# Setup statistics in `st0` on the Vector engine: scratch used for the reciprocal of the transformed-feature norm

A Trainium2 kernel in raw Bass, reviewed for correctness before it was run.

## The reference

~~~python
import numpy as np
import jax
import jax.numpy as jnp
def _softmax(x, axis=-1):
    return jax.nn.softmax(x, axis=axis)
def _gelu(x):
    return jax.nn.gelu(x, approximate=True)
def _silu(x):
    return jax.nn.silu(x)
def _sigmoid(x):
    return jax.nn.sigmoid(x)
def _layernorm(x, axis=-1, eps=1e-05):
    m = jnp.mean(x, axis=axis, keepdims=True)
    v = jnp.var(x, axis=axis, keepdims=True)
    return (x - m) / jnp.sqrt(v + eps)
def _scatter_add(tgt, idx, src, axis=0):
    return tgt.at[idx].add(src)
def _segment_sum(src, seg, n):
    return jax.ops.segment_sum(src, seg, n)
kernel_name = 'mk_adj_resnorm_d2_adj_r2_3b35c4'
def setup_inputs(seed: int=0):
    np.random.seed(seed)
    _w = jnp.asarray
    def _rec_inputs():
        import jax
        import jax.numpy as jnp
        _gk = jax.random.key(seed)
        x = -6.503e-05 + 0.07158 * jax.random.normal(jax.random.fold_in(_gk, 1), (8192, 128), jnp.float32)
        _a = jax.random.bernoulli(jax.random.fold_in(_gk, 2), 0.000244141, (8192, 8192))
        _a = jnp.logical_or(_a, jnp.eye(8192, dtype=bool))
        _af = _a.astype(jnp.float32)
        _af = _af / jnp.maximum(_af.sum(-1, keepdims=True), 1.0)
        adj = _af
        return (x, adj)
    x, adj = _rec_inputs()
    def _L0_gnn_setup():
        import jax, jax.numpy as jnp
        import numpy as np
        EPS = 1e-05
        MIN_NORM = 1e-15
        def _norm(x):
            return jnp.maximum(jnp.linalg.norm(x, axis=-1, keepdims=True), MIN_NORM)
        def _artanh(x):
            return jnp.arctanh(jnp.clip(x, -1.0 + EPS, 1.0 - EPS))
        def expmap0(u):
            un = _norm(u)
            return jnp.tanh(un) * u / un
        def logmap0(y):
            yn = _norm(y)
            return _artanh(yn) * y / yn
        def mobius_matvec(W, x):
            mx = x @ W
            xn = _norm(x)
            mxn = _norm(mx)
            res = jnp.tanh(mxn / xn * _artanh(xn)) * mx / mxn
            zero = jnp.all(mx == 0.0, axis=-1, keepdims=True)
            return jnp.where(zero, 0.0, res)
        def mobius_scalar_mul(r, x):
            xn = _norm(x)
            return jnp.tanh(r * _artanh(xn)) * x / xn
        def _clamp_abs(x, eps=1e-10):
            return jnp.where(x >= 0.0, jnp.maximum(x, eps), jnp.minimum(x, -eps))
        key = jax.random.key(seed)
        k1, k2, k3 = jax.random.split(key, 3)
        N, D_IN, D_OUT = (4096, 128, 128)
        AVG_DEG = 64.0
        v = 0.1 * jax.random.normal(k1, (N, D_IN), dtype=jnp.float32)
        X = expmap0(v)
        mask = (jax.random.uniform(k2, (N, N)) < AVG_DEG / N).astype(jnp.float32)
        mask = mask + jnp.eye(N, dtype=jnp.float32)
        A_hat = mask / mask.sum(-1, keepdims=True)
        W = jax.random.uniform(k3, (D_IN, D_OUT), dtype=jnp.float32)
        return {'X': X, 'A_hat': A_hat, 'W': W}
    _L0_gnn_all = _L0_gnn_setup()
    _L0_gnn_in = {k: v for k, v in _L0_gnn_all.items() if k in ('W',)}
    del _L0_gnn_all
    def _L1_gnn_setup():
        import jax, jax.numpy as jnp
        import numpy as np
        IN_DIM = 128
        OUT_DIM = 128
        N = 8192
        key = jax.random.key(seed)
        k_x, k_adj, k_w, k_b = jax.random.split(key, 4)
        x = jax.random.normal(k_x, (N, IN_DIM), dtype=jnp.float32)
        adj = jax.random.uniform(k_adj, (N, N), dtype=jnp.float32)
        bound = 1.0 / np.sqrt(2 * IN_DIM)
        W = jax.random.uniform(k_w, (OUT_DIM, 2 * IN_DIM), dtype=jnp.float32, minval=-bound, maxval=bound)
        b = jax.random.uniform(k_b, (OUT_DIM,), dtype=jnp.float32, minval=-bound, maxval=bound)
        return {'x': x, 'adj': adj, 'W': W, 'b': b}
    _L1_gnn_all = _L1_gnn_setup()
    _L1_gnn_in = {k: v for k, v in _L1_gnn_all.items() if k in ('W', 'b')}
    del _L1_gnn_all
    return {'x': x, 'adj': adj, 'L0_gnn_W': _L0_gnn_in['W'], 'L1_gnn_W': _L1_gnn_in['W'], 'L1_gnn_b': _L1_gnn_in['b']}
def reference(x, adj, L0_gnn_W, L1_gnn_W, L1_gnn_b):
    import jax
    import jax.numpy as jnp
    def _L0_gnn_ref(X, A_hat, W):
        import jax, jax.numpy as jnp
        import numpy as np
        EPS = 1e-05
        MIN_NORM = 1e-15
        def _norm(x):
            return jnp.maximum(jnp.linalg.norm(x, axis=-1, keepdims=True), MIN_NORM)
        def _artanh(x):
            return jnp.arctanh(jnp.clip(x, -1.0 + EPS, 1.0 - EPS))
        def expmap0(u):
            un = _norm(u)
            return jnp.tanh(un) * u / un
        def logmap0(y):
            yn = _norm(y)
            return _artanh(yn) * y / yn
        def mobius_matvec(W, x):
            mx = x @ W
            xn = _norm(x)
            mxn = _norm(mx)
            res = jnp.tanh(mxn / xn * _artanh(xn)) * mx / mxn
            zero = jnp.all(mx == 0.0, axis=-1, keepdims=True)
            return jnp.where(zero, 0.0, res)
        def mobius_scalar_mul(r, x):
            xn = _norm(x)
            return jnp.tanh(r * _artanh(xn)) * x / xn
        def _clamp_abs(x, eps=1e-10):
            return jnp.where(x >= 0.0, jnp.maximum(x, eps), jnp.minimum(x, -eps))
        XW = mobius_matvec(W, X)
        sq = jnp.sum(XW * XW, axis=-1, keepdims=True)
        gamma = 2.0 / jnp.maximum(1.0 - sq, EPS)
        nominator = A_hat @ (gamma * XW)
        denominator = _clamp_abs(A_hat @ (gamma - 1.0))
        two_mean = nominator / denominator
        m = mobius_scalar_mul(0.5, two_mean)
        r = A_hat.sum(-1, keepdims=True)
        AXW = mobius_scalar_mul(r, m)
        return expmap0(jax.nn.relu(logmap0(AXW)))
    def _L1_gnn_ref(x, adj, W, b):
        import jax, jax.numpy as jnp
        import numpy as np
        IN_DIM = 128
        OUT_DIM = 128
        N = 8192
        h_N = jnp.matmul(adj, x)
        h_cat = jnp.concatenate([x, h_N], axis=-1)
        out = jnp.maximum(jnp.einsum('nd,od->no', h_cat, W) + b, 0.0)
        return out
    x = _layernorm(x + _L0_gnn_ref(x, adj, L0_gnn_W), axis=-1)
    x = _layernorm(x + _L1_gnn_ref(x, adj, L1_gnn_W, L1_gnn_b), axis=-1)
    return x
_drawn_inputs = setup_inputs
def setup_inputs(seed=0):
    import zlib
    import numpy as np
    out = dict(_drawn_inputs(seed))
    spreads = {}
    factors = {}
    for name, (base, spread) in spreads.items():
        noise = np.random.default_rng([zlib.crc32(name.encode()), seed]).standard_normal(out[name].shape)
        drawn = base * np.exp(spread * noise) if base else spread * noise
        out[name] = jnp.asarray(drawn.astype(out[name].dtype))
    for name, factor in factors.items():
        out[name] = (out[name] * factor).astype(out[name].dtype)
    return out
~~~

## The kernel before

This version failed with a data race:

~~~text
RaceCondition: Single-core race (core 0)
WRITE(st0) without proper synchronization with prior op READ(st0) which is DVE instruction #63, but this WRITE is only synchronized with DVE instructions through #62.
Prior Instruction I-2990 : DVE TensorTensor wait:S[dve_step]>=59 out=[dt.float32@st0_set+192:[[512, 128], [1, 64]]] in=[dt.float32@st0_set+192:[[512, 128], [1, 64]], dt.float32@st0_set+320:[[512, 128], [1, 64]]] op=AluOpType.mult  update:S[setup_angle]++1
Current Instruction I-2991 : DVE Reciprocal out=[dt.float32@st0_set+320:[[512, 128], [1, 64]]] in=[dt.float32@st0_set+64:[[512, 128], [1, 64]]]  update:S[dve_step]++1
~~~

~~~python
from contextlib import ExitStack
import numpy as np
import concourse.bass as bass
from concourse import mybir
F32 = mybir.dt.float32
F32R = mybir.dt.float32r
BF16 = mybir.dt.bfloat16
ALU = mybir.AluOpType
ACT = mybir.ActivationFunctionType
X_AXIS = mybir.AxisListType.X
P = 128
N = 8192
D = 128
BLOCK = 1024
NB = N // BLOCK
TPB = BLOCK // P
NT = N // P
GT = 2
GROUPS = TPB // GT
BANK = 512
HALVES = BLOCK // BANK
SPLIT_SLOTS = 2
EXT = 4
EPS = 1e-5
MIN_NORM_SQ = 1e-30
DEN_EPS = 1e-10
CLIP = float(np.float32(1.0) - np.float32(EPS))
ATANH_CLIP = float(np.arctanh(np.float64(np.float32(CLIP))))
SERIES_BELOW = 0.25
SERIES = [1.0 / 15, 1.0 / 13, 1.0 / 11, 1.0 / 9, 1.0 / 7, 1.0 / 5, 1.0 / 3]
CHUNK_TILES = BANK // P
CHUNKS = NT // CHUNK_TILES
SETUP_SLICE = 8
def build(nc, adj_t, x, x_t, w0, w1_t, bias, out):
    with ExitStack() as ctx:
        def sb(name, shape, dt=F32):
            return ctx.enter_context(nc.sbuf_tensor(name, shape, dt))
        def ps(name, shape):
            return ctx.enter_context(nc.psum_tensor(name, shape, F32))
        def sem(name):
            return ctx.enter_context(nc.semaphore(name))
        feats = sb("feats", [P, 2, NT, D])
        partial = sb("partial", [P, NB, BLOCK])
        raw = sb("raw", [P, GROUPS, GT, BLOCK])
        a_hi = sb("a_hi", [P, SPLIT_SLOTS, GT, BLOCK], F32R)
        a_lo = sb("a_lo", [P, SPLIT_SLOTS, GT, BLOCK], F32R)
        f_hi = sb("f_hi", [P, SPLIT_SLOTS, 2, GT, D], F32R)
        f_lo = sb("f_lo", [P, SPLIT_SLOTS, 2, GT, D], F32R)
        f_ext = sb("f_ext", [P, SPLIT_SLOTS, GT, P], F32R)
        extras = sb("extras", [P, NT, EXT], F32R)
        sums_t = sb("sums_t", [P, BLOCK])
        ext_t = sb("ext_t", [EXT, BLOCK])
        x_res = sb("x_res", [P, TPB, D])
        big_a = sb("big_a", [P, TPB, D])
        big_b = sb("big_b", [P, TPB, D])
        x1_t = sb("x1_t", [P, BLOCK])
        y_out = sb("y_out", [P, TPB, D])
        w0_sb = sb("w0_sb", [P, D])
        w1_sb = sb("w1_sb", [P, 2, D])
        bias_sb = sb("bias_sb", [1, D])
        ones_row = sb("ones_row", [1, P])
        ident = sb("ident", [P, P])
        zeros = sb("zeros", [P, BANK], BF16)
        ext_rows = sb("ext_rows", [P, TPB, EXT])
        st = sb("st", [P, 16, TPB])
        st0 = sb("st0", [P, 8, NT])
        x_rows = feats[:, 1]
        x_cols = partial[:].rearrange("p a b -> p (a b)")
        p_l0 = ps("p_l0", [P, BLOCK])
        p_ext = ps("p_ext", [P, BLOCK])
        p_l1 = ps("p_l1", [P, BLOCK])
        p_misc = ps("p_misc", [P, BLOCK])
        banks = [t[:, h * BANK:(h + 1) * BANK] for t in (p_l0, p_ext, p_l1, p_misc) for h in range(HALVES)]
        misc_rows = p_misc[:].rearrange("p (t d) -> p t d", d=D)
        ident_zeroed = sem("ident_zeroed")
        ident_ready = sem("ident_ready")
        consts_ready = sem("consts_ready")
        weights_landed = sem("weights_landed")
        x_rows_landed = sem("x_rows_landed")
        x_cols_landed = sem("x_cols_landed")
        mx_ready = sem("mx_ready")
        mx_copied = sem("mx_copied")
        setup_ratio = sem("setup_ratio")
        setup_norms_sq = sem("setup_norms_sq")
        setup_norms = sem("setup_norms")
        setup_log = sem("setup_log")
        setup_angle = sem("setup_angle")
        setup_tanh = sem("setup_tanh")
        feats_ready = sem("feats_ready")
        raw_landed = [sem(f"raw_landed{s}") for s in range(GROUPS)]
        split_slot_free = sem("split_slot_free")
        f_hi_ready = sem("f_hi_ready")
        f_ready = sem("f_ready")
        a_hi_ready = sem("a_hi_ready")
        a_lo_ready = sem("a_lo_ready")
        sums_ready = sem("sums_ready")
        l0_copied = sem("l0_copied")
        ext_copied = sem("ext_copied")
        partial_copied = sem("partial_copied")
        rows_ready = sem("rows_ready")
        ext_read = sem("ext_read")
        mean_norm_sq = sem("mean_norm_sq")
        mean_norm = sem("mean_norm")
        ratio_ready = sem("ratio_ready")
        log_ready = sem("log_ready")
        relu_norm_sq = sem("relu_norm_sq")
        relu_norm = sem("relu_norm")
        relu_tanh = sem("relu_tanh")
        var0_ready = sem("var0_ready")
        std0_ready = sem("std0_ready")
        x1_ready = sem("x1_ready")
        x_res_landed = sem("x_res_landed")
        x1_staged = sem("x1_staged")
        x1t_ready = sem("x1t_ready")
        x1t_copied = sem("x1t_copied")
        hn_copied = sem("hn_copied")
        linear_ready = sem("linear_ready")
        linear_read = sem("linear_read")
        var1_ready = sem("var1_ready")
        std1_ready = sem("std1_ready")
        y_ready = sem("y_ready")
        y_stored = sem("y_stored")
        dve_step = sem("dve_step")
        class Steps:
            def __init__(self, base=0):
                self.base, self.n = base, 0
            def done(self, dve, instruction):
                self.n += 1
                instruction.then_inc(dve_step, 1)
                dve.wait_ge(dve_step, self.base + self.n)
        def wide(stat, width=D):
            return stat.unsqueeze(2).to_broadcast([P, stat.shape[1], width])
        def artanh(dve, steps, c, ratio_out, ratio_sem):
            num, den = ratio_out
            steps.done(dve, nc.vector.tensor_scalar(den, c, -1.0, 1.0, ALU.mult, ALU.add))
            steps.done(dve, nc.vector.reciprocal(den, den))
            steps.done(dve, nc.vector.tensor_scalar(num, c, 1.0, None, ALU.add))
            nc.vector.tensor_tensor(num, num, den, ALU.mult).then_inc(ratio_sem, 1)
        def artanh_end(dve, steps, c, log, t1, t2, result):
            steps.done(dve, nc.vector.tensor_tensor(t1, c, c, ALU.mult))
            steps.done(dve, nc.vector.tensor_scalar(t2, t1, SERIES[0], SERIES[1], ALU.mult, ALU.add))
            for coefficient in SERIES[2:] + [1.0]:
                steps.done(dve, nc.vector.tensor_tensor(t2, t2, t1, ALU.mult))
                steps.done(dve, nc.vector.tensor_scalar(t2, t2, coefficient, None, ALU.add))
            steps.done(dve, nc.vector.tensor_tensor(t2, t2, c, ALU.mult))
            steps.done(dve, nc.vector.tensor_scalar(log, log, 0.5, None, ALU.mult))
            steps.done(dve, nc.vector.tensor_tensor(t2, t2, log, ALU.subtract))
            steps.done(dve, nc.vector.tensor_scalar(t1, c, SERIES_BELOW, None, ALU.is_lt))
            steps.done(dve, nc.vector.tensor_tensor(t2, t2, t1, ALU.mult))
            steps.done(dve, nc.vector.tensor_tensor(result, log, t2, ALU.add))
        def centre(dve, steps, rows, square, mean, var, var_sem):
            steps.done(dve, nc.vector.tensor_reduce(mean, rows, X_AXIS, ALU.add))
            steps.done(dve, nc.vector.tensor_scalar(mean, mean, 1.0 / D, None, ALU.mult))
            steps.done(dve, nc.vector.tensor_tensor(rows, rows, wide(mean), ALU.subtract))
            steps.done(dve, nc.vector.tensor_tensor(square, rows, rows, ALU.mult))
            steps.done(dve, nc.vector.tensor_reduce(var, square, X_AXIS, ALU.add))
            nc.vector.tensor_scalar(var, var, 1.0 / D, EPS, ALU.mult, ALU.add).then_inc(var_sem, 1)
        def down(top, k):
            return k * -1 + top
        def visit_1a(i, j):
            return i * (2 * NB - 2) + j * 2
        def visit_1b(i, j):
            return i * (2 * NB - 2) + j * 2 + 2 * NB
        def visit_2a(j):
            return j * 2 + 2 * NB * NB
        def visit_2b(u, v):
            return u * (u + 1) + v * 2 + 2 * NB * (NB + 1)
        block = ctx.enter_context(nc.Block())
        @block.sync
        def _(sp):
            x_view = x.rearrange("(t p) d -> p t d", p=P)
            sp.dma_start(w0_sb[:], w0).then_inc(weights_landed, 16)
            for c in range(4):
                cols = slice(c * (N // 4), (c + 1) * (N // 4))
                sp.dma_start(x_cols[:, cols], x_t[:, cols]).then_inc(x_cols_landed, 16)
                sp.wait_ge(x_cols_landed, 16 * (c + 1))
            sp.dma_start(x_rows, x_view).then_inc(x_rows_landed, 16)
            sp.dma_start(w1_sb[:], w1_t.rearrange("(c p) o -> p c o", p=P)).then_inc(weights_landed, 16)
            sp.dma_start(bias_sb[:], bias).then_inc(weights_landed, 16)
            def load(i, j, n2):
                for g in range(GROUPS):
                    sp.wait_ge(a_lo_ready, n2 * (TPB // 2) + GT * (g + 1) - TPB)
                    sp.dma_start(raw[:, g], adj_t[i, j, g]).then_inc(raw_landed[g], 16)
            for g in range(GROUPS):
                sp.dma_start(raw[:, g], adj_t[0, 0, g]).then_inc(raw_landed[g], 16)
            with sp.Fori(1, NB) as j:
                load(0, j, visit_1a(0, j))
            with sp.Fori(1, NB) as i:
                with sp.Fori(i, NB) as j:
                    load(i, j, visit_1a(i, j))
                with sp.Fori(0, i) as j:
                    load(i, j, visit_1b(i, j))
            with sp.Fori(0, NB) as j:
                load(0, j, visit_2a(j))
            with sp.Fori(0, NB - 1) as u:
                with sp.Fori(0, u + 1) as v:
                    load(down(NB - 1, u), down(NB - 1, v), visit_2b(u, v))
        @block.gpsimd
        def _(pool):
            nc.gpsimd.memset(ident[:], 0.0).then_inc(ident_zeroed, 1)
            nc.gpsimd.memset(zeros[:], 0.0).then_inc(consts_ready, 1)
            nc.gpsimd.memset(ones_row[:], 1.0).then_inc(consts_ready, 1)
            pool.wait_ge(ident_zeroed, 1)
            nc.gpsimd.affine_select(out=ident[:], in_=ident[:], compare_op=ALU.not_equal, fill=1.0, base=0,
                                    pattern=[[-1, P]], channel_multiplier=1).then_inc(ident_ready, 1)
            x_view = x.rearrange("(b t p) d -> b p t d", p=P, t=TPB)
            pool.dma_start(x_res[:], x_view[0]).then_inc(x_res_landed, 16)
            with pool.Fori(1, NB) as i:
                pool.wait_ge(x1_ready, i)
                pool.dma_start(x_res[:], x_view[i]).then_inc(x_res_landed, 16)
            y_view = out.rearrange("(b t p) d -> b p t d", p=P, t=TPB)
            def stage_x1(i):
                nc.gpsimd.tensor_copy(x_res[:], feats[:, 1, bass.ds(i * TPB, TPB)]).then_inc(x1_staged, 1)
            pool.wait_ge(x1_ready, NB)
            stage_x1(0)
            pool.wait_ge(x1t_ready, 1)
            stage_x1(NB - 1)
            pool.wait_ge(y_ready, 1)
            pool.dma_start(y_view[0], y_out[:]).then_inc(y_stored, 16)
            with pool.Fori(2, NB) as s:
                pool.wait_ge(x1t_ready, s)
                stage_x1(down(NB, s))
                pool.wait_ge(y_ready, s)
                pool.dma_start(y_view[down(NB + 1, s)], y_out[:]).then_inc(y_stored, 16)
            pool.wait_ge(y_ready, NB)
            pool.dma_start(y_view[1], y_out[:]).then_inc(y_stored, 16)
            pool.wait_ge(y_stored, 16 * NB)
        @block.tensor
        def _(pe):
            pe.sem_inc(split_slot_free, SPLIT_SLOTS)
            pe.wait_ge(ident_ready, 1)
            pe.wait_ge(consts_ready, 2)
            pe.wait_ge(weights_landed, 16)
            for c in range(CHUNKS):
                if c % (CHUNKS // 4) == 0:
                    pe.wait_ge(x_cols_landed, 16 * (c // (CHUNKS // 4) + 1))
                if c >= len(banks):
                    pe.wait_ge(mx_copied, c - len(banks) + 1)
                for t in range(CHUNK_TILES):
                    mm = pe.matmul(banks[c % len(banks)][:, t * D:(t + 1) * D],
                                   x_cols[:, (c * CHUNK_TILES + t) * P:(c * CHUNK_TILES + t + 1) * P],
                                   w0_sb[:], start=True, stop=True)
                mm.then_inc(mx_ready, 1)
            def products(acc, stationary, moving, start):
                for h in range(HALVES):
                    mm = pe.matmul(acc[:, h * BANK:(h + 1) * BANK], stationary,
                                   moving[:, h * BANK:(h + 1) * BANK],
                                   start=start, stop=False, skip_group_check=True)
                return mm
            def visit(n2, layer0, layer1, first=False):
                for g in range(GROUPS):
                    s = g % SPLIT_SLOTS
                    group = n2 * (GROUPS // 2) + g
                    pe.wait_ge(f_ready, group * 2 + 2)
                    for t in range(GT):
                        pe.wait_ge(a_lo_ready, group * GT + (t + 1))
                        start = first and g == 0 and t == 0
                        hi, lo = a_hi[:, s, t], a_lo[:, s, t]
                        if layer0:
                            products(p_l0, f_hi[:, s, 0, t], hi, start)
                            products(p_l0, f_hi[:, s, 0, t], lo, False)
                            products(p_l0, f_lo[:, s, 0, t], hi, False)
                            products(p_ext, f_ext[:, s, t], hi, start)
                            mm = products(p_ext, f_ext[:, s, t], lo, False)
                        if layer1:
                            products(p_l1, f_hi[:, s, 1, t], hi, start and not layer0)
                            products(p_l1, f_hi[:, s, 1, t], lo, False)
                            mm = products(p_l1, f_lo[:, s, 1, t], hi, False)
                    mm.then_inc(split_slot_free, 1)
            def open_l1():
                for h in range(HALVES):
                    pe.matmul(p_l1[:, h * BANK:(h + 1) * BANK], zeros[:, 0:P], zeros[:],
                              start=True, stop=False, skip_group_check=True)
            def close():
                pe.matmul(p_l0[:, 0:1], zeros[:, 0:P], zeros[:, 0:1], start=False, stop=False,
                          skip_group_check=True).then_inc(sums_ready, 1)
            def turn_rows(i):
                pe.wait_ge(l0_copied, i + 1)
                pe.wait_ge(ext_copied, i + 1)
                pe.wait_ge(partial_copied, i + 1)
                for t in range(TPB):
                    pe.transpose(misc_rows[:, t], sums_t[:, t * P:(t + 1) * P], ident[:])
                for t in range(TPB):
                    mm = pe.transpose(p_l1[:, t * EXT:(t + 1) * EXT], ext_t[:, t * P:(t + 1) * P],
                                      ident[0:EXT, 0:EXT])
                mm.then_inc(rows_ready, 1)
            pe.wait_ge(mx_copied, CHUNKS)
            visit(0, True, False, first=True)
            with pe.Fori(1, NB) as j:
                visit(visit_1a(0, j), True, False)
            close()
            with pe.Fori(1, NB - 1) as i:
                turn_rows(i - 1)
                visit(visit_1a(i, i), True, False, first=True)
                with pe.Fori(i + 1, NB) as j:
                    visit(visit_1a(i, j), True, False)
                pe.wait_ge(ext_read, i)
                open_l1()
                with pe.Fori(0, i) as j:
                    visit(visit_1b(i, j), True, True)
                close()
            i = NB - 1
            turn_rows(i - 1)
            visit(visit_1a(i, i), True, False, first=True)
            pe.wait_ge(ext_read, i)
            open_l1()
            with pe.Fori(0, i) as j:
                visit(visit_1b(i, j), True, True)
            close()
            def turn_x1(s):
                pe.wait_ge(hn_copied, s + 1)
                pe.wait_ge(x1_staged, s + 1)
                for t in range(TPB):
                    mm = pe.transpose(p_misc[:, t * P:(t + 1) * P], x_res[:, t], ident[:])
                mm.then_inc(x1t_ready, 1)
            def linear(s):
                pe.wait_ge(x1t_copied, s + 1)
                for t in range(TPB):
                    o = misc_rows[:, t]
                    pe.matmul(o, x1_t[:, t * P:(t + 1) * P], w1_sb[:, 0], start=True, stop=False)
                    pe.matmul(o, sums_t[:, t * P:(t + 1) * P], w1_sb[:, 1], start=False, stop=False)
                    mm = pe.matmul(o, ones_row[:], bias_sb[:], start=False, stop=True)
                mm.then_inc(linear_ready, 1)
            turn_rows(NB - 1)
            pe.wait_ge(ext_read, NB)
            pe.wait_ge(weights_landed, 48)
            visit(visit_2a(0), False, True, first=True)
            with pe.Fori(1, NB) as j:
                visit(visit_2a(j), False, True)
            close()
            turn_x1(0)
            visit(visit_2b(0, 0), False, True, first=True)
            linear(0)
            close()
            with pe.Fori(1, NB - 1) as u:
                turn_x1(u)
                visit(visit_2b(u, 0), False, True, first=True)
                linear(u)
                with pe.Fori(1, u + 1) as v:
                    visit(visit_2b(u, v), False, True)
                close()
            turn_x1(NB - 1)
            linear(NB - 1)
        @block.scalar
        def _(act):
            act.wait_ge(x_rows_landed, 16)
            for c in range(CHUNKS):
                act.wait_ge(mx_ready, c + 1)
                nc.scalar.activation(feats[:, 0, c * CHUNK_TILES:(c + 1) * CHUNK_TILES],
                                     banks[c % len(banks)].rearrange("p (t d) -> p t d", d=D),
                                     ACT.Copy).then_inc(mx_copied, 1)
            act.wait_ge(setup_norms_sq, 1)
            nc.scalar.activation(st0[:, 0:2], st0[:, 0:2], ACT.Sqrt).then_inc(setup_norms, 1)
            act.wait_ge(setup_ratio, 1)
            nc.scalar.activation(st0[:, 3], st0[:, 3], ACT.Ln).then_inc(setup_log, 1)
            act.wait_ge(setup_angle, 1)
            nc.scalar.activation(st0[:, 3], st0[:, 3], ACT.Tanh).then_inc(setup_tanh, 1)
            def split(n2, j, g, layer0, layer1, x1_blocks):
                s = g % SPLIT_SLOTS
                group = n2 * (GROUPS // 2) + g
                act.wait_ge(split_slot_free, group + 1)
                tiles = bass.ds(j * TPB + g * GT, GT)
                if layer0 and not layer1:
                    act.wait_ge(feats_ready, j + 1)
                    nc.scalar.activation(f_hi[:, s, 0], feats[:, 0, tiles], ACT.Copy).then_inc(f_hi_ready, 1)
                elif layer1 and not layer0:
                    act.wait_ge(x1_ready, x1_blocks)
                    nc.scalar.activation(f_hi[:, s, 1], feats[:, 1, tiles], ACT.Copy).then_inc(f_hi_ready, 1)
                else:
                    act.wait_ge(x1_ready, x1_blocks)
                    nc.scalar.activation(f_hi[:, s], feats[:, :, tiles], ACT.Copy).then_inc(f_hi_ready, 1)
                act.wait_ge(raw_landed[g], n2 * 8 + 16)
                for t in range(GT):
                    nc.scalar.activation(a_hi[:, s, t], raw[:, g, t], ACT.Copy).then_inc(a_hi_ready, 1)
            def visit(n2, j, layer0, layer1, hooks=(), x1_blocks=None):
                for g in range(GROUPS):
                    split(n2, j, g, layer0, layer1, j + 1 if x1_blocks is None else x1_blocks)
                    if g < len(hooks):
                        hooks[g]()
            def copy_l0(i):
                act.wait_ge(sums_ready, i + 1)
                nc.scalar.activation(sums_t[:], p_l0[:], ACT.Copy).then_inc(l0_copied, 1)
            def post_a(i):
                act.wait_ge(mean_norm_sq, i + 1)
                nc.scalar.activation(st[:, 3], st[:, 3], ACT.Sqrt).then_inc(mean_norm, 1)
            def post_b(i):
                act.wait_ge(ratio_ready, i + 1)
                nc.scalar.activation(st[:, 5], st[:, 5], ACT.Ln).then_inc(log_ready, 1)
                act.wait_ge(relu_norm_sq, i + 1)
                nc.scalar.activation(st[:, 8], st[:, 8], ACT.Sqrt).then_inc(relu_norm, 1)
                act.wait_ge(relu_norm, i + 1)
                nc.scalar.activation(st[:, 9], st[:, 8], ACT.Tanh).then_inc(relu_tanh, 1)
                act.wait_ge(var0_ready, i + 1)
                nc.scalar.activation(st[:, 11], st[:, 11], ACT.Sqrt).then_inc(std0_ready, 1)
            def nothing():
                pass
            with act.Fori(0, NB) as j:
                visit(visit_1a(0, j), j, True, False)
            def first_1(i):
                visit(visit_1a(i, i), i, True, False,
                      [nothing, lambda: copy_l0(i - 1), nothing, lambda: post_a(i - 1)])
            with act.Fori(1, NB - 1) as i:
                first_1(i)
                with act.Fori(i + 1, NB) as j:
                    visit(visit_1a(i, j), j, True, False)
                post_b(i - 1)
                with act.Fori(0, i) as j:
                    visit(visit_1b(i, j), j, True, True)
            i = NB - 1
            first_1(i)
            post_b(i - 1)
            with act.Fori(0, i) as j:
                visit(visit_1b(i, j), j, True, True)
            def copy_x1t(s):
                act.wait_ge(x1t_ready, s + 1)
                nc.scalar.activation(x1_t[:], p_misc[:], ACT.Copy).then_inc(x1t_copied, 1)
            def end_root(s):
                act.wait_ge(var1_ready, s + 1)
                nc.scalar.activation(st[:, 13], st[:, 13], ACT.Sqrt).then_inc(std1_ready, 1)
            visit(visit_2a(0), 0, False, True,
                  [nothing, lambda: copy_l0(NB - 1), nothing, lambda: post_a(NB - 1)])
            post_b(NB - 1)
            with act.Fori(1, NB) as j:
                visit(visit_2a(j), j, False, True)
            visit(visit_2b(0, 0), NB - 1, False, True, [nothing, lambda: copy_x1t(0)])
            with act.Fori(1, NB - 1) as u:
                visit(visit_2b(u, 0), NB - 1, False, True,
                      [lambda: end_root(u - 1), lambda: copy_x1t(u)], x1_blocks=NB)
                with act.Fori(1, u + 1) as v:
                    visit(visit_2b(u, v), down(NB - 1, v), False, True, x1_blocks=NB)
            end_root(NB - 2)
            copy_x1t(NB - 1)
            end_root(NB - 1)
        @block.vector
        def _(dve):
            nc.vector.memset(f_ext[:].bitcast(F32), 0.0)
            setup = Steps()
            x_norm_sq, mx_norm_sq = st0[:, 0], st0[:, 1]
            dve.wait_ge(x_rows_landed, 16)
            slices = NT // SETUP_SLICE
            for c in range(slices):
                tiles = slice(c * SETUP_SLICE, (c + 1) * SETUP_SLICE)
                setup.done(dve, nc.vector.tensor_tensor(big_a[:], x_rows[:, tiles], x_rows[:, tiles], ALU.mult))
                setup.done(dve, nc.vector.tensor_reduce(x_norm_sq[:, tiles], big_a[:], X_AXIS, ALU.add))
            for c in range(slices):
                tiles = slice(c * SETUP_SLICE, (c + 1) * SETUP_SLICE)
                dve.wait_ge(mx_copied, (c + 1) * SETUP_SLICE // CHUNK_TILES)
                mx = feats[:, 0, tiles]
                setup.done(dve, nc.vector.tensor_tensor(big_a[:], mx, mx, ALU.mult))
                setup.done(dve, nc.vector.tensor_reduce(mx_norm_sq[:, tiles], big_a[:], X_AXIS, ALU.add))
            setup.done(dve, nc.vector.tensor_copy(st0[:, 2], mx_norm_sq))
            nc.vector.tensor_scalar(st0[:, 0:2], st0[:, 0:2], MIN_NORM_SQ, None, ALU.max).then_inc(setup_norms_sq, 1)
            dve.wait_ge(setup_norms, 1)
            x_norm, mx_norm = st0[:, 0], st0[:, 1]
            setup.done(dve, nc.vector.tensor_scalar(st0[:, 4], x_norm, CLIP, None, ALU.min))
            artanh(dve, setup, st0[:, 4], (st0[:, 3], st0[:, 5]), setup_ratio)
            dve.wait_ge(setup_log, 1)
            artanh_end(dve, setup, st0[:, 4], st0[:, 3], st0[:, 5], st0[:, 6], st0[:, 3])
            setup.done(dve, nc.vector.reciprocal(st0[:, 5], x_norm))
            setup.done(dve, nc.vector.tensor_tensor(st0[:, 5], st0[:, 5], mx_norm, ALU.mult))
            nc.vector.tensor_tensor(st0[:, 3], st0[:, 3], st0[:, 5], ALU.mult).then_inc(setup_angle, 1)
            setup.done(dve, nc.vector.reciprocal(st0[:, 5], mx_norm))
            dve.wait_ge(setup_tanh, 1)
            scale, sq, gamma, g1 = st0[:, 3], st0[:, 4], st0[:, 6], st0[:, 7]
            setup.done(dve, nc.vector.tensor_tensor(scale, scale, st0[:, 5], ALU.mult))
            setup.done(dve, nc.vector.tensor_tensor(sq, scale, scale, ALU.mult))
            setup.done(dve, nc.vector.tensor_tensor(sq, sq, st0[:, 2], ALU.mult))
            setup.done(dve, nc.vector.tensor_scalar(sq, sq, -1.0, 1.0, ALU.mult, ALU.add))
            setup.done(dve, nc.vector.tensor_scalar(sq, sq, EPS, None, ALU.max))
            setup.done(dve, nc.vector.reciprocal(gamma, sq))
            setup.done(dve, nc.vector.tensor_scalar(gamma, gamma, 2.0, None, ALU.mult))
            setup.done(dve, nc.vector.tensor_tensor(scale, scale, gamma, ALU.mult))
            setup.done(dve, nc.vector.tensor_scalar(g1, gamma, -1.0, None, ALU.add))
            setup.done(dve, nc.vector.tensor_copy(extras[:, :, 0], g1))
            setup.done(dve, nc.vector.tensor_tensor(extras[:, :, 1], g1, extras[:, :, 0].bitcast(F32), ALU.subtract))
            setup.done(dve, nc.vector.tensor_scalar(extras[:, :, 2], g1, 0.0, 1.0, ALU.mult, ALU.add))
            setup.done(dve, nc.vector.tensor_scalar(extras[:, :, 3], g1, 0.0, None, ALU.mult))
            for j in range(NB):
                tiles = slice(j * TPB, (j + 1) * TPB)
                nc.vector.tensor_tensor(feats[:, 0, tiles], feats[:, 0, tiles], wide(scale[:, tiles]),
                                        ALU.mult).then_inc(feats_ready, 1)
            def split(n2, j, g, layer0, layer1):
                s = g % SPLIT_SLOTS
                group = n2 * (GROUPS // 2) + g
                tiles = bass.ds(j * TPB + g * GT, GT)
                dve.wait_ge(f_hi_ready, group + 1)
                which = slice(0 if layer0 else 1, 2 if layer1 else 1)
                for w in range(which.start, which.stop):
                    low = nc.vector.tensor_tensor(f_lo[:, s, w], feats[:, w, tiles],
                                                  f_hi[:, s, w].bitcast(F32), ALU.subtract)
                    if w == which.start:
                        low.then_inc(f_ready, 1 if layer0 else 2)
                if layer0:
                    low = nc.vector.tensor_copy(f_ext[:, s, :, 0:EXT], extras[:, tiles].bitcast(F32))
                    low.then_inc(f_ready, 1)
                for t in range(GT):
                    dve.wait_ge(a_hi_ready, group * GT + (t + 1))
                    nc.vector.tensor_tensor(a_lo[:, s, t], raw[:, g, t], a_hi[:, s, t].bitcast(F32),
                                            ALU.subtract).then_inc(a_lo_ready, 1)
            def visit(n2, j, layer0, layer1, hooks=()):
                for g in range(GROUPS):
                    split(n2, j, g, layer0, layer1)
                    if g < len(hooks):
                        hooks[g]()
            def copy_sums(i, layer1):
                dve.wait_ge(sums_ready, i + 1)
                nc.vector.tensor_copy(ext_t[:], p_ext[0:EXT, :]).then_inc(ext_copied, 1)
                if layer1:
                    nc.vector.tensor_copy(partial[:, i], p_l1[:]).then_inc(partial_copied, 1)
                else:
                    nc.vector.memset(partial[:, i], 0.0).then_inc(partial_copied, 1)
            den, weight, sign, norm, clipped, log, t1, t2, relu_sq, tanh, mean, std = (st[:, c] for c in range(12))
            def post_a(i, steps):
                dve.wait_ge(rows_ready, i + 1)
                nc.vector.tensor_copy(ext_rows[:], p_l1[:, 0:TPB * EXT].rearrange("p (t e) -> p t e", e=EXT))\
                    .then_inc(ext_read, 1)
                dve.wait_ge(ext_read, i + 1)
                steps.done(dve, nc.vector.tensor_tensor(den, ext_rows[:, :, 0], ext_rows[:, :, 1], ALU.add))
                steps.done(dve, nc.vector.tensor_scalar(sign, den, 0.0, None, ALU.is_ge))
                steps.done(dve, nc.vector.tensor_scalar(sign, sign, 2.0, -1.0, ALU.mult, ALU.add))
                steps.done(dve, nc.vector.tensor_tensor(den, den, sign, ALU.mult))
                steps.done(dve, nc.vector.tensor_scalar(den, den, DEN_EPS, None, ALU.max))
                steps.done(dve, nc.vector.tensor_tensor(den, den, sign, ALU.mult))
                steps.done(dve, nc.vector.reciprocal(den, den))
                steps.done(dve, nc.vector.tensor_tensor(big_a[:], misc_rows, wide(den), ALU.mult))
                steps.done(dve, nc.vector.tensor_tensor(big_b[:], big_a[:], big_a[:], ALU.mult))
                steps.done(dve, nc.vector.tensor_reduce(norm, big_b[:], X_AXIS, ALU.add))
                nc.vector.tensor_scalar(norm, norm, MIN_NORM_SQ, None, ALU.max).then_inc(mean_norm_sq, 1)
            def post_b(i, steps):
                dve.wait_ge(mean_norm, i + 1)
                steps.done(dve, nc.vector.tensor_scalar(clipped, norm, CLIP, None, ALU.min))
                artanh(dve, steps, clipped, (log, t1), ratio_ready)
                dve.wait_ge(log_ready, i + 1)
                artanh_end(dve, steps, clipped, log, t1, t2, log)
                r = ext_rows[:, :, 2]
                steps.done(dve, nc.vector.tensor_scalar(sign, r, 0.0, None, ALU.is_ge))
                steps.done(dve, nc.vector.tensor_scalar(sign, sign, 2.0, -1.0, ALU.mult, ALU.add))
                steps.done(dve, nc.vector.tensor_tensor(weight, r, sign, ALU.mult))
                steps.done(dve, nc.vector.tensor_tensor(weight, weight, log, ALU.mult))
                steps.done(dve, nc.vector.tensor_scalar(weight, weight, 0.5, ATANH_CLIP, ALU.mult, ALU.min))
                steps.done(dve, nc.vector.reciprocal(t1, norm))
                steps.done(dve, nc.vector.tensor_tensor(weight, weight, t1, ALU.mult))
                steps.done(dve, nc.vector.tensor_tensor(weight, weight, sign, ALU.mult))
                steps.done(dve, nc.vector.tensor_tensor(big_a[:], big_a[:], wide(weight), ALU.mult))
                steps.done(dve, nc.vector.tensor_scalar(big_a[:], big_a[:], 0.0, None, ALU.max))
                steps.done(dve, nc.vector.tensor_tensor(big_b[:], big_a[:], big_a[:], ALU.mult))
                steps.done(dve, nc.vector.tensor_reduce(relu_sq, big_b[:], X_AXIS, ALU.add))
                nc.vector.tensor_scalar(relu_sq, relu_sq, MIN_NORM_SQ, None, ALU.max).then_inc(relu_norm_sq, 1)
                dve.wait_ge(relu_tanh, i + 1)
                steps.done(dve, nc.vector.reciprocal(t1, relu_sq))
                steps.done(dve, nc.vector.tensor_tensor(tanh, tanh, t1, ALU.mult))
                steps.done(dve, nc.vector.tensor_tensor(big_a[:], big_a[:], wide(tanh), ALU.mult))
                dve.wait_ge(x_res_landed, 16 * i + 16)
                steps.done(dve, nc.vector.tensor_tensor(big_a[:], big_a[:], x_res[:], ALU.add))
                centre(dve, steps, big_a[:], big_b[:], mean, std, var0_ready)
                dve.wait_ge(std0_ready, i + 1)
                steps.done(dve, nc.vector.reciprocal(t1, std))
                nc.vector.tensor_tensor(feats[:, 1, bass.ds(i * TPB, TPB)], big_a[:], wide(t1), ALU.mult)\
                    .then_inc(x1_ready, 1)
            def nothing():
                pass
            with dve.Fori(0, NB) as j:
                visit(visit_1a(0, j), j, True, False)
            POST_STEPS = 56
            def first_1(i, layer1, steps):
                visit(visit_1a(i, i), i, True, False,
                      [nothing, lambda: copy_sums(i - 1, layer1), nothing, lambda: post_a(i - 1, steps)])
            def end_1(i):
                return Steps(setup.n + POST_STEPS * i)
            def check(steps, n):
                assert steps.n == n, (steps.n, n)
            with dve.Fori(1, 2) as i:
                steps = end_1(0)
                first_1(1, False, steps)
                with dve.Fori(2, NB) as j:
                    visit(visit_1a(1, j), j, True, False)
                post_b(0, steps)
                check(steps, POST_STEPS)
                visit(visit_1b(1, 0), 0, True, True)
            with dve.Fori(2, NB - 1) as i:
                steps = end_1(i - 1)
                first_1(i, True, steps)
                with dve.Fori(i + 1, NB) as j:
                    visit(visit_1a(i, j), j, True, False)
                post_b(i - 1, steps)
                with dve.Fori(0, i) as j:
                    visit(visit_1b(i, j), j, True, True)
            i = NB - 1
            steps = end_1(i - 1)
            first_1(i, True, steps)
            post_b(i - 1, steps)
            with dve.Fori(0, i) as j:
                visit(visit_1b(i, j), j, True, True)
            def add_sums(i, s):
                dve.wait_ge(sums_ready, NB + s + 1)
                nc.vector.tensor_tensor(sums_t[:], p_l1[:], partial[:, i], ALU.add).then_inc(hn_copied, 1)
            def end_a(i, s, steps):
                dve.wait_ge(linear_ready, s + 1)
                linear_steps = nc.vector.tensor_scalar(big_a[:], misc_rows, 0.0, None, ALU.max)
                linear_steps.then_inc(linear_read, 1)
                dve.wait_ge(linear_read, s + 1)
                steps.done(dve, nc.vector.tensor_tensor(big_a[:], big_a[:], feats[:, 1, bass.ds(i * TPB, TPB)],
                                                        ALU.add))
                centre(dve, steps, big_a[:], big_b[:], st[:, 12], st[:, 13], var1_ready)
            def end_b(s, steps, wait_store):
                dve.wait_ge(std1_ready, s + 1)
                steps.done(dve, nc.vector.reciprocal(st[:, 14], st[:, 13]))
                if wait_store:
                    dve.wait_ge(y_stored, 16 * s)
                nc.vector.tensor_tensor(y_out[:], big_a[:], wide(st[:, 14]), ALU.mult).then_inc(y_ready, 1)
            END_STEPS = 7
            def end_2(s):
                return Steps(setup.n + POST_STEPS * NB + END_STEPS * s)
            steps = end_1(NB - 1)
            visit(visit_2a(0), 0, False, True,
                  [nothing, lambda: copy_sums(NB - 1, True), nothing, lambda: post_a(NB - 1, steps)])
            post_b(NB - 1, steps)
            with dve.Fori(1, NB) as j:
                visit(visit_2a(j), j, False, True)
            visit(visit_2b(0, 0), NB - 1, False, True, [nothing, lambda: add_sums(0, 0)])
            steps = end_2(0)
            end_a(0, 0, steps)
            with dve.Fori(1, NB - 1) as u:
                steps = end_2(u - 1)
                steps.n = END_STEPS - 1
                visit(visit_2b(u, 0), NB - 1, False, True,
                      [lambda: end_b(u - 1, steps, True), lambda: add_sums(down(NB, u), u)])
                check(steps, END_STEPS)
                steps = end_2(u)
                end_a(down(NB, u), u, steps)
                check(steps, END_STEPS - 1)
                with dve.Fori(1, u + 1) as v:
                    visit(visit_2b(u, v), down(NB - 1, v), False, True)
            steps = end_2(NB - 2)
            steps.n = END_STEPS - 1
            end_b(NB - 2, steps, True)
            add_sums(1, NB - 1)
            steps = end_2(NB - 1)
            end_a(1, NB - 1, steps)
            end_b(NB - 1, steps, True)
def kernel(x, adj, L0_gnn_W, L1_gnn_W, L1_gnn_b):
    import concourse.bacc as bacc
    from concourse.bass_utils import run_bass_kernel_spmd
    x, adj, w0, w1, b = (np.asarray(a) for a in (x, adj, L0_gnn_W, L1_gnn_W, L1_gnn_b))
    adj_t = adj.reshape(NB, BLOCK, NB, GROUPS, GT, P).transpose(0, 2, 3, 5, 4, 1)
    arrays = {
        "adj_t": np.ascontiguousarray(adj_t),
        "x": np.ascontiguousarray(x),
        "x_t": np.ascontiguousarray(x.T),
        "w0": np.ascontiguousarray(w0),
        "w1_t": np.ascontiguousarray(w1.T),
        "bias": np.ascontiguousarray(b.reshape(1, D)),
    }
    nc = bacc.Bacc("TRN2", target_bir_lowering=False, num_devices=1)
    ins = [nc.dram_tensor(n, a.shape, F32, kind="ExternalInput").ap() for n, a in arrays.items()]
    out = nc.dram_tensor("out", (N, D), F32, kind="ExternalOutput").ap()
    build(nc, *ins, out)
    r = run_bass_kernel_spmd(nc, [arrays], core_ids=[0])
    return r.results[0]["out"]
~~~

## The change

The kernel runs a hyperbolic graph layer, a residual layernorm, a GraphSAGE-style linear layer and a second layernorm, streaming adjacency blocks through split fp32r matmuls with hand-placed semaphores. The change computes the reciprocal of `mx_norm` into slot 7 of `st0` instead of slot 5. The Vector engine can then compute it while the Scalar engine takes the tanh, without writing the operand that the preceding multiply still reads. Slot 7 is free until `g1` is written into it later.

~~~diff
--- before.py
+++ after.py
@@ -458,12 +458,12 @@
             artanh_end(dve, setup, st0[:, 4], st0[:, 3], st0[:, 5], st0[:, 6], st0[:, 3])
             setup.done(dve, nc.vector.reciprocal(st0[:, 5], x_norm))
             setup.done(dve, nc.vector.tensor_tensor(st0[:, 5], st0[:, 5], mx_norm, ALU.mult))
             nc.vector.tensor_tensor(st0[:, 3], st0[:, 3], st0[:, 5], ALU.mult).then_inc(setup_angle, 1)
-            setup.done(dve, nc.vector.reciprocal(st0[:, 5], mx_norm))
+            setup.done(dve, nc.vector.reciprocal(st0[:, 7], mx_norm))
             dve.wait_ge(setup_tanh, 1)
             scale, sq, gamma, g1 = st0[:, 3], st0[:, 4], st0[:, 6], st0[:, 7]
-            setup.done(dve, nc.vector.tensor_tensor(scale, scale, st0[:, 5], ALU.mult))
+            setup.done(dve, nc.vector.tensor_tensor(scale, scale, st0[:, 7], ALU.mult))
             setup.done(dve, nc.vector.tensor_tensor(sq, scale, scale, ALU.mult))
             setup.done(dve, nc.vector.tensor_tensor(sq, sq, st0[:, 2], ALU.mult))
             setup.done(dve, nc.vector.tensor_scalar(sq, sq, -1.0, 1.0, ALU.mult, ALU.add))
             setup.done(dve, nc.vector.tensor_scalar(sq, sq, EPS, None, ALU.max))
~~~

## The check

The check is the build for the chip, then a run in the instruction-level simulator with its race detector on. The run must end, and the outputs must be finite and agree with the reference within bounds. The ways it can end:

A. it passes
B. a data race: two accesses to the same memory (SBUF, PSUM or DRAM) that nothing orders, a PSUM bank conflict among them
C. a semaphore race: a wait that different increments can meet, or an increment or clear that is not ordered with a wait and can change what the wait sees
D. deadlock or hang: instructions wait on each other for ever, whether the build finds the cycle, the simulator stops, or the run times out
E. NaN or inf turns up in an output or on the way
F. wrong values: finite, but they differ from the reference by more than the check allows
G. a read of memory that was never written or still holds another tile's data, or an access out of bounds
H. the build refuses the kernel: no space, an operand or instruction that the hardware rules do not allow, or a check of the builder such as low-precision accumulation
I. the chip stops the program with an error

## The review, before the run

**The edited lines.** `reciprocal(st0[:, 7], mx_norm)` reads slot 1 and writes slot 7, which nothing has touched before. The multiply in front of it uses slots 3 and 5, and the concurrent Tanh uses slot 3. `scale * st0[:, 7]` follows both a `setup.done` wait and `setup_tanh`. `g1` overwrites slot 7 only after several more waited steps. The number of setup steps is unchanged, so later `Steps` bases hold. The reported race is closed.

**Vector-engine self-ordering afterwards.** Unwaited tails are ordered through other engines.
- The first seven `x1_ready` multiplies are covered by the later `ext_read` wait, before `den` and `big_a` are rewritten.
- The `y_ready` multiply is covered by `hn_copied`, then PE, then `linear_ready`.
- `post_a` plus `post_b` is 10+1+3+20+12+3+1+5+1 = 56 steps, and an ending is 7. Both match the constants.

**Split slots.** `split_slot_free` starts at 2 and gains 1 per group. Group G waits for G+1, so it needs groups up to G-2 finished. `f_ready` gains 2 per group in all three layer modes. `f_hi_ready` gains 1, and `a_hi_ready` and `a_lo_ready` gain 2. Raw reloads wait for `a_lo_ready` of the previous visit. Safe.

**PSUM.** Behind each `turn_rows`, `p_l0`, `p_ext` and `p_l1` are rewritten only after `l0_copied`, `ext_copied` and `partial_copied`. `turn_rows` rewrites `p_misc` after the earlier `post_a`, by Vector order through `partial_copied`. `open_l1` waits for `ext_read`. The eight banks are disjoint. No conflict found.

**Visit numbering.** The first pass is visits 0 to 63, `visit_2a` is 64 to 71 and `visit_2b` is 72 to 99. The formulas agree on all engines.

**Row hand-over in the loop.** For i = 1..7, PE does `turn_rows(i - 1)` and then `visit(visit_1a(i, i), ...)`. It waits for `ext_read` only after its 1a visits. ACT and DVE copy after group 1, PE then consumes groups 0 and 1, groups 2 and 3 get slots, and `post_a` runs after group 3. This works.

**Hand-over into 2a, the least trusted place.** Here PE runs:

`turn_rows(NB - 1)`
`pe.wait_ge(ext_read, NB)`
`visit(visit_2a(0), False, True, first=True)`

The wait comes before the visit, because `p_l1` holds the transposed extras and the visit restarts `p_l1`. `ext_read` is incremented only in `post_a`. The seven `first_1` calls give 7. The eighth is `post_a(NB - 1, steps)`, the fourth hook of the DVE's own visit 64, called after `split` of group 3.

Counting slots at that point: PE has finished 64 visits, or 256 groups, so `split_slot_free` is 2 + 256 = 258.
- ACT group 0 of visit 64 waits for 257 and group 1 for 258. Both pass.
- `copy_l0(7)` and `copy_sums(7)` run because `sums_ready` is 8, so `turn_rows(7)` completes.
- ACT group 2 waits for 259, which needs PE to finish group 256, the first group of visit 64.
- PE will not start that group until `ext_read` reaches 8.
- DVE waits for `f_hi_ready` >= 259 in group 2 and never reaches the hook after group 3.

The cycle is PE on `ext_read`, DVE on `f_hi_ready`, ACT on `split_slot_free`, and back to PE. No other increment feeds any of the three. With `SPLIT_SLOTS = 2`, a hook after group 3 cannot precede PE's first group. The earlier race stopped the simulator in setup, so this point had not been reached.

**Numerics and initial state.** Clips and norm floors keep the logs and reciprocals finite. `f_ext` is zeroed, and `partial` is written before `add_sums` reads it. The previous version reached simulation and the edit only changes a slot, so a build refusal is unlikely.

Chances: A 2%, B 4%, C 1%, D 90%, E 1%, F 1%, G 0.5%, H 0.3%, I 0.2%.

Forecast: D

## The result

The version deadlocked.

~~~text
DeadlockException: Deadlock detected!
simulate(): machine quiescent with 7 timeline(s) still parked — deadlock:
  core 0 I-1500: parked on SemWait { wait: SyncWait { sync_type: semaphore, id: 129, ant_name: Some("ext_read"), wait_mode: sem_ge_imm, wait_value: Some(8), wait_reg: None }, receive_overhead_ns: 12 }
  core 0 I-2562: parked on SemWait { wait: SyncWait { sync_type: semaphore, id: 119, ant_name: Some("split_slot_free"), wait_mode: sem_ge_imm, wait_value: Some(259), wait_reg: None }, receive_overhead_ns: 4 }
  core 0 I-351: parked on SemWait { wait: SyncWait { sync_type: semaphore, id: 139, ant_name: Some("x1_ready"), wait_mode: sem_ge_imm, wait_value: Some(8), wait_reg: None }, receive_overhead_ns: 35 }
  core 0 I-353: parked on DeviceAcquire { device: Engine { engine: Pool, component: WAIT_STAGE }, role: OTHER, parts: DeviceParts { mask: 65535, mode: 0 } }
  core 0 I-355: parked on DeviceAcquire { device: Engine { engine: Pool, component: WAIT_STAGE }, role: OTHER, parts: DeviceParts { mask: 65535, mode: 0 } }
  core 0 I-4492: parked on SemWait { wait: SyncWait { sync_type: semaphore, id: 120, ant_name: Some("f_hi_ready"), wait_mode: sem_ge_imm, wait_value: Some(259), wait_reg: None }, receive_overhead_ns: 11 }
  core 0 I-5096: parked on SemWait { wait: SyncWait { sync_type: semaphore, id: 123, ant_name: Some("a_lo_ready"), wait_mode: sem_ge_reg, wait_value: None, wait_reg: Some("SP_tmp_243") }, receive_overhead_ns: 0 }
  Core 0: ACT waits for PE, PE waits for DVE, DVE waits for ACT.
  The program has branches, so an instruction said to be still to come may never run.
  Core 0: ACT is stuck at I-2562 (EventSemaphore, just before kernel.py:368): split_slot_free (Sem119) is 258 and must be >= 259. PE I-1514 (Matmult, kernel.py:246) would add 1, but comes 13 instructions after I-1500, where PE is stuck; 19 more instructions would add to it.
  Core 0: PE is stuck at I-1500 (EventSemaphore, just before kernel.py:246): ext_read (Sem129) is 7 and must be >= 8. DVE I-4505 (TensorCopy, kernel.py:515) would add 1, but comes 8 instructions after I-4492, where DVE is stuck.
  Core 0: DVE is stuck at I-4492 (EventSemaphore, just before kernel.py:489): f_hi_ready (Sem120) is 258 and must be >= 259. ACT I-2563 (Activation, kernel.py:368) would add 1, but comes 1 instruction after I-2562, where ACT is stuck; 17 more instructions would add to it.
  Core 0: PL is stuck at I-351 (TensorCopy, kernel.py:213): x1_ready (Sem139) is 7 and must be >= 8. DVE I-4628 (TensorTensor, kernel.py:558) would add 1, but comes 70 instructions after I-4492, where DVE is stuck.
[cut]
~~~

## The repair

A later version passed the same check. Against the failing version:

~~~diff
--- before.py
+++ after.py
@@ -510,10 +510,11 @@
                 else:
                     nc.vector.memset(partial[:, i], 0.0).then_inc(partial_copied, 1)
             den, weight, sign, norm, clipped, log, t1, t2, relu_sq, tanh, mean, std = (st[:, c] for c in range(12))
-            def post_a(i, steps):
+            def read_ext(i):
                 dve.wait_ge(rows_ready, i + 1)
                 nc.vector.tensor_copy(ext_rows[:], p_l1[:, 0:TPB * EXT].rearrange("p (t e) -> p t e", e=EXT))\
                     .then_inc(ext_read, 1)
+            def post_a(i, steps):
                 dve.wait_ge(ext_read, i + 1)
                 steps.done(dve, nc.vector.tensor_tensor(den, ext_rows[:, :, 0], ext_rows[:, :, 1], ALU.add))
                 steps.done(dve, nc.vector.tensor_scalar(sign, den, 0.0, None, ALU.is_ge))
@@ -564,7 +565,8 @@
             POST_STEPS = 56
             def first_1(i, layer1, steps):
                 visit(visit_1a(i, i), i, True, False,
-                      [nothing, lambda: copy_sums(i - 1, layer1), nothing, lambda: post_a(i - 1, steps)])
+                      [nothing, lambda: copy_sums(i - 1, layer1), lambda: read_ext(i - 1),
+                       lambda: post_a(i - 1, steps)])
             def end_1(i):
                 return Steps(setup.n + POST_STEPS * i)
             def check(steps, n):
@@ -613,7 +615,8 @@
                 return Steps(setup.n + POST_STEPS * NB + END_STEPS * s)
             steps = end_1(NB - 1)
             visit(visit_2a(0), 0, False, True,
-                  [nothing, lambda: copy_sums(NB - 1, True), nothing, lambda: post_a(NB - 1, steps)])
+                  [nothing, lambda: (copy_sums(NB - 1, True), read_ext(NB - 1)), nothing,
+                   lambda: post_a(NB - 1, steps)])
             post_b(NB - 1, steps)
             with dve.Fori(1, NB) as j:
                 visit(visit_2a(j), j, False, True)
~~~

## Which parts matter

Each of these was run through the same check:

- only the part of the repair at lines 517 to 517 (from `dve.wait_ge(ext_read, i + 1)`) of the failing version: deadlocked, as before
- the repair without its part at lines 567 to 567 (from `[nothing, lambda: copy_sums(i - 1, layer1), nothing, lambda: post_a(i `) of the failing version: deadlocked, as before
- the repair without its part at lines 616 to 616 (from `[nothing, lambda: copy_sums(NB - 1, True), nothing, lambda: post_a(NB `) of the failing version: deadlocked, as before

## Why

The edit under review is not the cause. Moving the reciprocal to `st0[:, 7]` ended the reported race. The run then went through setup and the whole first pass with the detector on, and stopped at an older fault in the hand-over into `visit_2a(0)`.

**Code order there.** Visit 64 is `visit_2a(0)`. Its first argument is 2·64 = 128, so its groups are 128·(4//2) + g = 256 to 259.

- PE, in order: `turn_rows(NB - 1)`, then `pe.wait_ge(ext_read, NB)`, then `visit(visit_2a(0), False, True, first=True)`, whose groups raise `split_slot_free`.
- ACT, in order: split of group 256, split of group 257 followed by `copy_l0(NB - 1)`, then split of group 258. That split starts with `act.wait_ge(split_slot_free, group + 1)`, which is 259, and raises `f_hi_ready` after it.
- DVE, in order: split 256, split 257, `copy_sums(NB - 1, True)`, split 258, split 259, then the hook `post_a(NB - 1, steps)`. Only `post_a` raises `ext_read`.

**The counts.** `split_slot_free` starts at `SPLIT_SLOTS` = 2 and gains 1 per finished group. After 256 groups it is 258, so groups 256 and 257 pass and group 258 needs 259. `ext_read` is 7 after the seven `first_1` calls. `f_hi_ready` is 258 after group 257.

**The cycle.**
- ACT at group 258 waits for PE to finish group 256, which lies after PE's `ext_read` wait.
- PE waits for the eighth `ext_read`, which lies in DVE's hook after split 259.
- DVE is at split 258 and waits for the `f_hi_ready` that ACT would raise just after the wait where ACT is parked.

The tool prints exactly 258 of 259, 7 of 8 and 258 of 259. The Pool wait on `x1_ready` follows from this, since DVE's eighth increment lies later in DVE's code. So does the SP wait on `a_lo_ready`, since DVE makes no more low parts.

The same hooks in `first_1` are harmless, because there PE runs `visit(visit_1a(i, i), ...)` before it waits for `ext_read`. Slots come free while DVE is still on its way to the hook.

**The repair.** The copy out of `p_l1`, with its `rows_ready` wait and `ext_read` increment, becomes `read_ext`. For visit 64 it joins the second hook, directly after `copy_sums`. It now needs only `rows_ready`, which PE raises in `turn_rows` before the `ext_read` wait. `turn_rows` in turn needs only copies made after group 257, whose slot was free. PE can then pass its wait, finish group 256 and free the slot. The third hook would be too late, because it comes after split 258.

This is a cure: the producer now stands ahead of the wait that depended on it, and PE still cannot restart `p_l1` before the extras are read.

**The parts.** Without the visit-64 hook change, the eighth `ext_read` has no producer and the check still deadlocks. The `first_1` change is needed too, by the code for a like reason: once the copy has left `post_a`, the first seven increments need a caller. Without them the first `post_a` waits on an increment that DVE itself would make only later, in visit 64, behind that wait. Line 517 alone defines a second `post_a` without the copy, which shadows the first, so `ext_read` is never raised at all. Those runs report only that they deadlocked, and the places where they stopped are not shown.

Not settled: whether `first_1` had to move its copy to the third hook. Calling `read_ext` just before `post_a` in the fourth hook should also serve (not run).

## On a chip

A chip would hang too: the three engines wait on counts that only the others' later instructions could raise, and nothing times these waits out inside the program. This rests on the counts in the code and on the Trainium skill's "Debugging Trainium Hangs", which names an unsatisfiable set of semaphore waits as a usual cause of a hung kernel.

## The review in hindsight

The review was right in both letter and place. The deciding step was to put numbers on the slot count at the hand-over: "PE has finished 64 visits, or 256 groups, so `split_slot_free` is 2 + 256 = 258." From that it followed that "ACT group 2 waits for 259, which needs PE to finish group 256", and the tool printed the same 258 and 259, with `ext_read` 7 of 8 and `f_hi_ready` 258 of 259.

It also compared the two places that use the same hooks. In the first-pass loop it noted that PE waits for `ext_read` "only after its 1a visits", and at 2a that "The wait comes before the visit". That difference is why the seven earlier hand-overs do not expose the fault. It separated the sound slot edit from the older fault, and explained why the earlier run had not got this far. No flaw in the argument shows up against the result.

## What to carry to other kernels

When a run stops early on one fault, the code after that point is untested, so a sound fix of that fault says nothing about the rest; trace it to the end. Where work is hooked into a pipelined loop, compare the number of buffer slots with the group after which the hook runs: with only two slots, a hook after group 3 cannot release a consumer that waits for that hook before it starts group 0. Check each use of a shared hook separately, because the consumer may wait before its groups in one place and after them in another. When an increment moves out of a helper, give every caller its new producer.
